# A change to a kernel

A Trainium2 kernel in raw Bass. Each change is traced through the code before it is run; then its result is given, and at the end why.

## The inputs

From the reference program:

~~~python
kernel_name = 'mk_pixart_resid_d2_seqx_r2_3b6e33'
~~~

The reference program's inputs, by name, type and shape:

~~~text
x: float32 [4, 2048, 512]
ctx_1024: float32 [4, 77, 512]
condB_tau: float32 [4]
fside_BxS2_0: float32 [4, 77]
L0_xcond_Wq: float32 [512, 512]
L0_xcond_bq: float32 [512]
L0_xcond_Wk: float32 [512, 512]
L0_xcond_bk: float32 [512]
L0_xcond_Wv: float32 [512, 512]
L0_xcond_bv: float32 [512]
L0_xcond_Wo: float32 [512, 512]
L0_xcond_bo: float32 [512]
L0_ffn_Win: float32 [512, 64]
L0_ffn_bin_: float32 [64]
L0_ffn_W1: float32 [64, 16]
L0_ffn_b1: float32 [64, 16]
L0_ffn_W2: float32 [64, 16]
L0_ffn_b2: float32 [64]
L0_ffn_Wout: float32 [64, 512]
L0_ffn_bout: float32 [512]
L1_xcond_Wq: float32 [512, 512]
L1_xcond_bq: float32 [512]
L1_xcond_Wk: float32 [512, 512]
L1_xcond_bk: float32 [512]
L1_xcond_Wv: float32 [512, 512]
L1_xcond_bv: float32 [512]
L1_xcond_Wo: float32 [512, 512]
L1_xcond_bo: float32 [512]
L1_ffn_ln_w: float32 [512]
L1_ffn_ln_b: float32 [512]
L1_ffn_Wqkv: float32 [1536, 512]
L1_ffn_Wout_l: float32 [512, 512]
L1_ffn_rt_q: float32 [1, 512]
L1_ffn_rt_kv: float32 [1, 512]
L1_ffn_gamma: float32 [512]
L1_ffn_Wq: float32 [512, 512]
L1_ffn_Wkv: float32 [1024, 512]
L1_ffn_Wout_h: float32 [512, 512]
L1_ffn_null_kv: float32 [2, 8, 64]
L1_ffn_null_q: float32 [512]
~~~

## The kernel

This version passes the check below. Parts that the changes do not touch are left out, as marked.

~~~python
import math
from contextlib import ExitStack
import concourse.bass as bass
from concourse import mybir
ALU = mybir.AluOpType
ACT = mybir.ActivationFunctionType
X = mybir.AxisListType.X
F = mybir.dt.float32
I32 = mybir.dt.int32
R = mybir.dt.float32r
B, S, D = 4, 2048, 512
NK = 77
NQ, NKV = 256, 512
NT = B * S // 128
NB = NT // 4
# ... lines 16 to 29 left out
class Banks:
    def __init__(self, pool):
        self.pool, self.turn, self.at, self.item = list(pool), 0, {}, {}
    def take(self, item):
        bank = self.pool[self.turn % len(self.pool)]
        self.turn += 1
        before = self.item.get(bank)
        self.item[bank], self.at[item] = item, bank
        return bank, before
# ... lines 39 to 50 left out
def mid(ap, n):
# ... lines 52 to 129 stand in the diff
        for k in range(19):
# ... lines 131 to 134 left out
def walk_b(prep=nothing, wl=nothing, scores=nothing, softexp=nothing, ptrans=nothing, pv=nothing, otrans=nothing,
           wo=nothing, loadxy=nothing, rt=nothing, gath=nothing, loadh=nothing):
# ... lines 137 to 145 left out
    for n in range(NT + 2):
        cur, p1, p2 = n < NT, 1 <= n <= NT, n >= 2
# ... lines 148 to 213 left out
def build(nc, a, out):
    PE, V, A, G, SY = nc.tensor, nc.vector, nc.scalar, nc.gpsimd, nc.sync
    Once.base.clear()
    pe, ve, ac, gp, sy = (Once(e) for e in (PE, V, A, G, SY))
    with ExitStack() as top:
        def sems(names):
            return [top.enter_context(nc.semaphore(s)) for s in names.split()]
# ... lines 221 to 239 left out
        def mms(outp, pairs):
            for i, (l, r) in enumerate(pairs):
                m = PE.matmul(outp, l, r, start=(i == 0), stop=(i == len(pairs) - 1))
            return m
        def mms3(outp, parts, first=True, final=True):
            for i, (lh, ll, rh, rl) in enumerate(parts):
                PE.matmul(outp, lh, rh, start=(first and i == 0), stop=False)
                PE.matmul(outp, lh, rl, start=False, stop=False)
                m = PE.matmul(outp, ll, rh, start=False, stop=(final and i == len(parts) - 1))
            return m
        def turn4(bank, src):
            for c in range(4):
                m = PE.transpose(ps[:, bank, 128 * c:128 * c + 128], src[:, 128 * c:128 * c + 128], ident[:, :])
            return m
        def quad(bank):
# ... lines 255 to 261 stand in the diff
        mvx = sb("mvx", [128, NT, 2])
        rsx = sb("rsx", [128, NT])
        comb = sb("comb", [128, NT])
# ... lines 265 to 267 left out
        xn = sb("xn", [128, 4, D])
# ... lines 269 to 271 left out
        at = arena("arena_x", 8192)
        xT = [at(f"xT{i}", 4096 * i, [128, 2, 4, D], R) for i in (0, 1)]
# ... lines 274 to 280 left out
        sb = alloc(pa)
        st, mv = sb("st", [128, 2, 4, 6]), sb("mv", [128, 2, 4, 2])
        vepsl, nm_, rs = sb("vepsl", [128, 2, 4]), sb("nm_", [128, 2, 4]), sb("rs", [128, 2, 4])
        Wq = [sb(f"Wq{i}", [128, 4, D], R) for i in (0, 1)]
        Wo = [sb(f"Wo{i}", [128, 4, D], R) for i in (0, 1)]
        Win = [sb(f"Win{i}", [128, 4, 128], R) for i in (0, 1)]
# ... lines 287 to 321 stand in the diff
        st_x3 = sems("st_x30 st_x31 st_x32 st_x33")
        pe_kv, pe_bias, pe_q, pe_s, pe_pt, pe_pv, pe_wo, pe_win, pe_wout = sems(
            "pe_kv pe_bias pe_q pe_s pe_pt pe_pv pe_wo pe_win pe_wout")
        pe_xt = sems("pe_xt0 pe_xt1")
        v_init, v_kv, v_feed, v_wlo, v_kb = sems("v_init v_kv v_feed v_wlo v_kb")
        v_eps, v_xlo = sems("v_eps0 v_eps1"), sems("v_xlo0 v_xlo1")
        v_sadd, v_max, v_den, v_olo, v_x, v_vx, v_sc, v_comb, v_acc, v_xf, v_bl = sems(
            "v_sadd v_max v_den v_olo v_x v_vx v_sc v_comb v_acc v_xf v_bl")
        a_whi, a_q, a_exp, a_pt, a_ohi, a_st, a_relu, a_zx = sems("a_whi a_q a_exp a_pt a_ohi a_st a_relu a_zx")
        a_ln, a_xhi = sems("a_ln0 a_ln1"), sems("a_xhi0 a_xhi1")
        g_chain, g_sub, g_norm, g_rx, g_cf = sems("g_chain g_sub g_norm g_rx g_cf")
# ... lines 333 to 339 stand in the diff
                 "xT": lambda s, u, t: (v_xlo[s], 4 * u + t + 1),
                 "Q": lambda u, c: (a_q, 4 * u + c + 1),
                 "win": lambda u: (a_st, u + 1),
                 "wout": lambda u, t: (v_xf, 4 * u + t + 1),
                 "S": lambda n, g: (v_sadd, 4 * n + g + 1),
                 "PT": lambda n, g: (a_pt, 4 * n + g + 1),
                 "PV": lambda n: (v_olo, n + 1),
                 "Wo": lambda n: (v_x, n + 1),
# ... lines 348 to 365 stand in the diff
            return n // 16
        def tensor_a():
            def setkv(L, k):
# ... lines 369 to 374 left out
                else:
# ... lines 376 to 378 left out
                    mms(ps[0:NK, p, :], [(ctxT[:, i, o:o + NK], wv[:, i, :]) for i in range(4)]).then_inc(pe_kv, 1)
            def turn(s, u, t):
                p = take("xT", s, u, t)
# ... lines 382 to 412 stand in the diff
                pe.wait_ge(a_q, 4 * u + 4)
                pe.wait_ge(v_kb, 4 * (kvi(n) + 1))
                mms(ps[:, p, 0:308], [(QT[:, u % 2, g, 128 * t:128 * t + 128],
                                       KB[kvi(n) % 2][:, g, :])]).then_inc(pe_s, 1)
            def ptrans(n, g):
# ... lines 418 to 423 left out
            def pv(n, f):
# ... lines 425 to 433 left out
            def wo(n):
                p = take("Wo", n)
                pe.wait_ge(v_olo, n + 1)
                pe.wait_ge(v_wlo, WO[n // NT])
                mms3(ps[:, p, :], [(OTp[0][:, n % 2, c, :], OTp[1][:, n % 2, c, :], Wo[0][:, c, :], Wo[1][:, c, :])
                                   for c in range(4)]).then_inc(pe_wo, 1)
            def wbias(k):
# ... lines 441 to 448 left out
                elif k == 9:
                    p = take("wbo")
                    pe.wait_ge(g_cf, 4)
                    mms(ps[:, p, :], [(cF[:, 128 * i:128 * i + 128], raw[:, i, 2 * D:3 * D])
                                      for i in range(4)]).then_inc(pe_bias, 1)
            for k in range(8):
# ... lines 455 to 464 stand in the diff
                    ve.wait_ge(pe_kv, 8 * L + k + 1)
                    ve.wait_ge(v_init, 2)
                    p = bank("K", L, k)
# ... lines 468 to 470 left out
                    m.then_inc(v_kv, 1)
                else:
                    b = k - 4
# ... lines 474 to 480 stand in the diff
                else:
                    ve.wait_ge(*x_loaded(u))
# ... lines 483 to 489 stand in the diff
                m.then_inc(v_chain, vc.up())
# ... lines 491 to 493 left out
                V.tensor_scalar(vepsl[:, s, :], mv[:, s, :, 1], 1e-5, None, ALU.add).then_inc(v_eps[s], 1)
            def low(s, u, t):
                ve.wait_ge(a_xhi[s], 4 * u + t + 1)
# ... lines 497 to 533 stand in the diff
                L, b = divmod(i, 4)
                ve.wait_ge(v_init, 1)
                ve.wait_ge(v_kv, 8 * L + 4)
                ve.wait_ge(pe_s, 64 * (i - 1))
# ... lines 538 to 552 stand in the diff
                ve.wait_ge(v_init, 3)
# ... lines 554 to 561 left out
            def norm(n):
                ve.wait_ge(a_exp, n + 1)
                V.tensor_reduce(dn[:, n % 2, :], Sb[:, n % 3, :].rearrange("p (h k) -> p h k", h=16), X,
# ... lines 565 to 575 stand in the diff
                ve.wait_ge(pe_wo, n + 1)
                ve.wait_ge(g_bias[0], n + 1)
                V.tensor_tensor(x, ps[:, bank("Wo", n), :], x, ALU.add).then_inc(v_x, 1)
# ... lines 579 to 587 left out
            def route(n):
                m = n - NT
                ve.wait_ge(a_zx, m + 1)
# ... lines 591 to 597 stand in the diff
                    ve.wait_ge(g_rx, m + 1)
                    V.tensor_tensor(comb[:, q], rsx[:, q], rsx[:, q], ALU.mult).then_inc(v_chain, vc.up())
# ... lines 600 to 603 left out
            def wbias(k):
# ... lines 605 to 609 left out
                elif k == 9:
                    ve.wait_ge(pe_bias, 4)
                    ve.wait_ge(g_bias[0], 2 * NT)
                    V.tensor_copy(bo[:, :], ps[:, bank("wbo"), :]).then_inc(v_bl, 1)
            V.memset(KB[0][:, :, :], 0.0)
# ... lines 615 to 621 stand in the diff
                setkv(0, k)
            for k in range(4):
                ve.wait_ge(a_whi, k + 1)
# ... lines 625 to 631 left out
            for k in range(4):
                ve.wait_ge(a_whi, k + 5)
                V.tensor_tensor(Wo[1][:, k, :], QT[:, 1, k, :], Wo[0][:, k, :].bitcast(F),
                                ALU.subtract).then_inc(v_wlo, 1)
            for k in range(4):
# ... lines 637 to 644 stand in the diff
                if s:
                    ac.wait_ge(v_x, 4 * u + t + 1)
# ... lines 647 to 709 stand in the diff
                if f:
# ... lines 711 to 722 stand in the diff
            A.dma_start(wk, a["wk1"]).then_inc(ld_wk, 16)
            ac.wait_ge(pe_kv, 8)
            A.dma_start(wv, a["wv1"]).then_inc(ld_wv, 16)
            ac.wait_ge(ld_wq, 16)
            for k in range(4):
                A.copy(Wq[0][:, k, :], QT[:, 0, k, :]).then_inc(a_whi, 1)
# ... lines 729 to 741 stand in the diff
                G.tensor_tensor(nm_[:, s, :], nm_[:, s, :], rs[:, s, :], ALU.mult).then_inc(g_nm[s], 1)
            def bias(s, u, t):
                row = cF if s else bo
# ... lines 745 to 764 stand in the diff
                    gp.wait_ge(v_max, n + 1)
                    G.tensor_tensor(sv, sv, last(mx[:, n % 2, :], NK), ALU.subtract).then_inc(g_sub, 1)
            def norm(n):
                sv = Sb[:, n % 3, :].rearrange("p (h k) -> p h k", h=16)
                gp.wait_ge(v_den, n + 1)
                G.tensor_tensor(sv, sv, last(dn[:, n % 2, :], NK), ALU.mult).then_inc(g_norm, 1)
            def wo(n):
# ... lines 772 to 777 left out
            def route(n):
# ... lines 779 to 785 left out
            def wbias(k):
                if k == 0:
                    gp.wait_ge(g_bias[1], NT)
                    for i in range(4):
                        G.tensor_copy(cF[:, 128 * i:128 * i + 128],
# ... lines 791 to 797 stand in the diff
                    sy.wait_ge(v_kv, 8 * L + k + 1)
                    SY.dma_start(Vd[L, k - 4], stage[:, :]).then_inc(st_V, 16)
            def kv(i, part):
# ... lines 801 to 804 left out
                sy.wait_ge(st_V, 64 * (L + 1))
                sy.wait_ge(pe_pv, 32 * (i - 1))
# ... lines 807 to 851 stand in the diff
                if n >= NT:
                    m = n - NT
                    sy.wait_ge(v_x, n + 1)
                    sy.wait_ge(st_x3[m % 4], 16 * (m // 4))
                    SY.dma_start(X3d[128 * m:128 * m + 128, :], x_of(n // 4)[:, n % 4, :]).then_inc(st_x3[m % 4], 16)
            def raws():
                sy.wait_ge(pe_q, 8 * NB)
                sy.wait_ge(pe_win, NB)
                for k in range(4):
                    SY.dma_start(raw[:, k, :], a["wqkv"][:, k, :]).then_inc(ld_raw, 16)
# ... lines 862 to 864 left out
            SY.dma_start(hh[0:NK, 0, :], a["bv0"]).then_inc(ld_ctx, 16)
            SY.dma_start(hh[0:NK, 1, :], a["bv1"]).then_inc(ld_ctx, 16)
            block(0)
# ... lines 868 to 882 stand in the diff
        vector_a()
# ... lines 884 to 888 left out
        at = arena("arena_w", 12288)
# ... lines 890 to 893 left out
        XH = at("XH", 8192, [128, 8, D])
        sb = alloc(top)
# ... lines 896 to 901 stand in the diff
        On = sb("OnB", [128, 2, D])
# ... lines 903 to 913 left out
        rout = sb("route", [128, 4, 128])
# ... lines 915 to 922 left out
        ld_w2, ld_h = sems("ld_w2 ld_h")
# ... lines 924 to 982 left out
        def tensor_b():
# ... lines 984 to 1018 left out
            def ptrans(n, q):
                p = take_b("PT", n, q)
                pe.wait_ge(ba_exp, n + 1)
                turn4(p, Sw[:, n % 2, 512 * q:512 * q + 512]).then_inc(b_pt, 1)
            def pv(n, p):
# ... lines 1024 to 1036 left out
                turn4(p, On[:, n % 2, :]).then_inc(b_ot, 1)
            def wo(n, part):
# ... lines 1039 to 1045 stand in the diff
                if part:
                    m.then_inc(b_wo, 1)
            def rt(k):
# ... lines 1049 to 1058 left out
                    m.then_inc(b_rt, 1)
                elif k < BITS - 2:
# ... lines 1061 to 1066 stand in the diff
                    p = take_b("rt", ITERS + k - BITS - 1)
                    pe.wait_ge(bv_z, 3 + ITERS - 1 + k - BITS)
# ... lines 1069 to 1082 left out
        def vector_b():
            def ln(n):
                ve.wait_ge(ld_xl[n % 6], 16 * (n // 6 + 1))
                ve.wait_ge(b_xt, n - 2)
                V.tensor_scalar(xn[:, n % 3, :], XL[:, n % 6, :], mvx[:, n, 0:1], comb[:, n:n + 1],
                                ALU.subtract, ALU.mult).then_inc(bv_ln, 1)
# ... lines 1089 to 1097 left out
                    V.tensor_tensor(xU[1][:, :, q], quad(bank_b("xT", n)), xU[0][:, :, q].bitcast(F),
                                    ALU.subtract).then_inc(bv_xlo, 1)
# ... lines 1100 to 1114 left out
            def scores(n, p):
                which = 1 if n % 16 == 0 else 2 if n % 16 == 15 else 0
                s = n % 2
# ... lines 1118 to 1124 stand in the diff
                if p:
# ... lines 1126 to 1128 left out
            def pv(n, p):
# ... lines 1130 to 1136 left out
            def wo(n, part):
                if part:
                    x = XY[:, n % 3, :]
                    ve.wait_ge(b_wo, n + 1)
                    ve.wait_ge(ld_xy[n % 3], 16 * (n // 3 + 1))
                    V.tensor_tensor(x, ps[:, bank_b("Wo", n), :], x, ALU.add).then_inc(bv_y, 1)
            def rt(k):
# ... lines 1144 to 1336 left out
            def ptrans(n, q):
                ac.wait_ge(b_pt, 4 * n + q + 1)
                ac.wait_ge(b_pv, 2 * n)
                A.copy(PU[:, 4 * q:4 * q + 4, :], quad(bank_b("PT", n, q))).then_inc(ba_pt, 1)
# ... lines 1341 to 1344 left out
            def softexp(n):
                ac.wait_ge(bg_sub, n + 1)
                A.activation(Sw[:, n % 2, :], Sw[:, n % 2, :], ACT.Exp).then_inc(ba_exp, 1)
# ... lines 1348 to 1360 left out
        def gpsimd_b():
# ... lines 1362 to 1381 left out
            def scores(n, p):
                if p:
                    sv = Sw[:, n % 2, :].rearrange("p (h n) -> p h n", h=8)
                    gp.wait_ge(bv_max, n + 1)
                    G.tensor_tensor(sv, sv, last(mw[:, n % 2, :], 256), ALU.subtract).then_inc(bg_sub, 1)
            def wo(n, part):
# ... lines 1388 to 1394 stand in the diff
            walk_b(prep=prep, scores=scores, wo=wo, gath=gath_g)
        def sync_b():
# ... lines 1397 to 1399 left out
            def prep(i, k):
                if k < 4 and 4 * i + k + 6 < NT:
                    load_xl(4 * i + k + 6)
# ... lines 1403 to 1406 left out
            def wo(n, part):
                if part:
                    sy.wait_ge(bv_y, n + 1)
                    SY.dma_start(Yd[128 * n:128 * n + 128, :], XY[:, n % 3, :]).then_inc(st_y[n % 3], 16)
                    sy.wait_ge(bg_yo, n + 1)
                    SY.dma_start(out[128 * n:128 * n + 128, :], yo[:, n % 2, :]).then_inc(st_o[n % 2], 16)
            def rt(k):
# ... lines 1414 to 1430 left out
                load_xl(n)
# ... lines 1432 to 1437 stand in the diff
            for k in range(2):
                sy.wait_ge(st_o[k], 16 * (NT // 2))
# ... lines 1440 to 1448 left out
        sb = alloc(pc)
# ... lines 1450 to 1582 left out
                    V.tensor_tensor(xh[1][:, :, q], quad(bank_c("xT", x)), xh[0][:, :, q].bitcast(F),
                                    ALU.subtract).then_inc(cv_xlo, 1)
# ... lines 1585 to 1602 left out
                V.tensor_reduce(m0[:, s, h:h + 1], ps[:, bank_c("S", m), :], X, ALU.max).then_inc(v_chain, vc.up())
# ... lines 1604 to 1623 left out
                V.tensor_tensor(o2, ps[:, bank_c("PV", x), 0:260].rearrange("p (h e) -> p h e", e=65), o2,
                                ALU.add).then_inc(cv_on2, 1)
# ... lines 1626 to 1640 left out
                V.scalar_tensor_tensor(oh[:, g % 2, :], ps[:, bank_c("Wo", g), :], fg[:, b % 3, qt:qt + 1],
                                       yg[:, b % 3, qt, :], ALU.mult, ALU.add).then_inc(c_fin, 1)
# ... lines 1643 to 1679 left out
            def wout(g):
                ac.wait_ge(c_ot, g + 1)
                ac.wait_ge(c_wo, g - 1)
                A.copy(OTh[0][:, g % 2, :, :], quad(bank_c("OT", g))).then_inc(ca_ohi, 1)
# ... lines 1684 to 1692 left out
            def wout(g):
                gp.wait_ge(c_fin, g + 1)
                G.indirect_dma_start(out, bass.IndirectOffsetOnAxis(idx[:, g:g + 1], 0), oh[:, g % 2, :],
                                     None).then_inc(sc[g % 2], 16)
# ... lines 1697 to 1750 left out
    cols = np.zeros((128, 16), np.float32)
# ... lines 1752 to 1790 left out
~~~

## The check

Each version is built for the chip and then run in the instruction-level simulator with its race detector on. The run must end, and the outputs must be finite and agree with the reference within bounds. A version can fail by a data race, a semaphore race, a deadlock, NaN or inf, wrong values, a read of memory that it has not written, or a refusal by the build. The simulator fills memory that was never written with NaN and refuses most reads of bytes that still belong to an earlier tile.

## Change 1, to the kernel above

~~~diff
--- before.py
+++ after.py
@@ -52,78 +52,85 @@
     return ap.unsqueeze(1).broadcast_to([ap.shape[0], n, ap.shape[1]])
 def nothing(*_):
     pass
-PREP = (0, 2, 4, 6, 8, 10, 12, 15, 17, 19, 21)
-LATE = (12, 13, 14, 15, 16, 17, 18, 19, 20, 21, 22)
-FEED = (0, 1, 2, 3, 4, 5, 6, 7, 8, 9, 10, 11, 12, 13, 14, 15, 16)
-def slot_a(z, prep, feed, kv, setkv, loadx, loadx19, new_q, new_o, raws, wbias):
+PREP = {"stats": (0,), "aggr": (1,), "rstd": (2,), "ln": (4, 5, 7, 9), "bias": (5, 6, 8, 10), "turn": (6, 8, 10, 12),
+        "low": (7, 9, 11, 13), "q": (16, 18, 20, 22)}
+FEED = {"stats": (0,), "aggr": (1,), "rstd": (2,), "ln": (4, 5, 7, 9), "bias": (5, 6, 8, 10), "turn": (6, 8, 10, 12),
+        "low": (7, 9, 11, 13), "win": (15,), "relu": (17, 19, 21, 23), "accu": (18, 20, 22, 24), "wout": (26, 27, 28, 29)}
+def slot_a(z, step):
     p, s = divmod(z, 24)
     if p == 0 and s < 8:
-        setkv(1, s)
-    if p == 15 and s < 4:
-        new_q(s)
-    if p == 16 and s == 14:
-        new_o()
-    if s == 9:
-        loadx(p)
-    if p == 17 and s == 18:
-        loadx19()
+        step("setkv", 1, s)
+    if p == 15 and s < 8:
+        step(("whi", "wlo")[s % 2], s // 2)
+    if p == 16 and 14 <= s < 18:
+        step("whi", 4 + s - 14)
+    if p == 16 and 15 <= s < 19:
+        step("wlo", 4 + s - 15)
+    if s == 21:
+        step("loadx", p)
     if p == 31:
         if s == 6:
-            raws()
+            step("raws")
         if 12 <= s < 22:
-            wbias(s - 12)
+            step("wbias", s - 12)
     if p < 31:
         if (p + 1) % 4 == 0 and s in (0, 3):
-            kv((p + 1) // 4, s // 3)
-        at = LATE if p in (15, 16, 17) else PREP
-        if s in at:
-            prep(p + 1, at.index(s))
-    f, s = divmod(z - 39, 24)
-    if 0 <= f < NB and s in FEED:
-        feed(f, FEED.index(s))
-def walk_a(scores=nothing, softexp=nothing, norm=nothing, ptrans=nothing, pv=nothing, wo=nothing, route=nothing,
-           prep=nothing, feed=nothing, kv=nothing, setkv=nothing, loadx=nothing, loadx19=nothing, new_q=nothing,
-           new_o=nothing, raws=nothing, wbias=nothing):
-    side = (prep, feed, kv, setkv, loadx, loadx19, new_q, new_o, raws, wbias)
-    kv(0, 0)
-    kv(0, 1)
-    for k in range(11):
-        prep(0, k)
+            step("kv", (p + 1) // 4, s // 3)
+        for name, at in PREP.items():
+            if s in at:
+                step(name, 0, p + 1, at.index(s))
+    for f in ((z - 39) // 24 - 1, (z - 39) // 24):
+        for name, at in FEED.items():
+            if 0 <= f < NB and z - 39 - 24 * f in at:
+                step(name, 1, f, at.index(z - 39 - 24 * f))
+def walk_a(**do):
+    def step(name, *key):
+        do.get(name, nothing)(*key)
+    step("kv", 0, 0)
+    step("kv", 0, 1)
+    for z in range(24):
+        for name, at in PREP.items():
+            if z in at:
+                step(name, 0, 0, at.index(z))
     for n in range(2 * NT + 4):
         cur, p1, p2, p3 = n < 2 * NT, 1 <= n <= 2 * NT, 2 <= n < 2 * NT + 2, 3 <= n < 2 * NT + 3
-        if n - 4 >= NT:
-            route(n - 4)
         if cur:
-            scores(n, 0)
-            scores(n, 1)
+            step("scores", n, 0)
+            step("scores", n, 1)
         if p1:
-            norm(n - 1)
+            step("softexp", n - 1)
+        if p3:
+            step("olo", n - 3)
         if p2:
-            ptrans(n - 2, 0)
+            step("ptrans", n - 2, 0)
         if cur:
-            scores(n, 2)
+            step("scores", n, 2)
         if p2:
-            ptrans(n - 2, 1)
+            step("ptrans", n - 2, 1)
         if cur:
-            scores(n, 3)
-        slot_a(6 * n, *side)
+            step("scores", n, 3)
+        if p1:
+            step("norm", n - 1)
+        slot_a(6 * n, step)
         if p2:
-            ptrans(n - 2, 2)
-        slot_a(6 * n + 1, *side)
+            step("ptrans", n - 2, 2)
+        slot_a(6 * n + 1, step)
         if p2:
-            ptrans(n - 2, 3)
+            step("ptrans", n - 2, 3)
         if p3:
-            wo(n - 3)
-        slot_a(6 * n + 2, *side)
+            step("wo", n - 3)
+        slot_a(6 * n + 2, step)
+        if 0 <= n - 4 - NT:
+            step("zrow", n - 4)
         if p2:
-            pv(n - 2, 0)
-        slot_a(6 * n + 3, *side)
+            step("pv", n - 2, 0)
+        slot_a(6 * n + 3, step)
         if p2:
-            pv(n - 2, 1)
-        if cur:
-            softexp(n)
-        slot_a(6 * n + 4, *side)
-        slot_a(6 * n + 5, *side)
+            step("pv", n - 2, 1)
+        slot_a(6 * n + 4, step)
+        if 0 <= n - 4 - NT:
+            step("route", n - 4)
+        slot_a(6 * n + 5, step)
 def slot_b(z, prep, gath):
     p, s = divmod(z, 16)
     if p + 1 < NB:
@@ -255,7 +262,7 @@
             return ps[:, bank, :].rearrange("p (c n) -> p c n", c=4)
         sb = alloc(top)
         ps = top.enter_context(nc.psum_tensor("ps", [128, 8, 512], F))
-        ident, grp, tri = sb("ident", [128, 128]), sb("grp", [128, 128]), sb("tri", [128, 128])
+        ident = sb("ident", [128, 128])
         mhalf = sb("mhalf", [128, 8])
         cols = sb("cols", [128, 16])
         scol = sb("scol", [128, 2, NT])
@@ -287,35 +294,35 @@
         OTp = [sb(f"OTp{i}", [128, 2, 4, 128], R) for i in (0, 1)]
         bq = sb("bq", [128, 2, 4])
         cF = sb("cF", [128, D])
-        rt_ = sb("rt", [128, 2, D])
         KT = [sb(f"KT{L}", [128, 4, B * NK]) for L in (0, 1)]
+        rt_ = KT[0][:, :, :].rearrange("p c n -> p (c n)")[:, 0:2 * D].rearrange("p (r d) -> p r d", r=2)
         KB = [sb(f"KB{s}", [128, 4, 4 * NK]) for s in (0, 1)]
         VS = sb("VS", [NK, 2, D])
         Wout = sb("Wout", [128, D])
         fcol = sb("fcol", [128, 32])
         dlt = sb("dlt", [128, B, NK])
-        XB = sb("XB", [128, 4, 4, D])
+        XB = sb("XB", [128, 5, 4, D])
         QT = sb("QT", [128, 2, 4, D])
         Sb = sb("Sb", [128, 3, 16 * NK])
         PT = sb("PT", [NK, 16, 128])
+        stage = PT[:, 0:4, :].rearrange("p c n -> p (c n)")
         mx, dn = sb("mx", [128, 2, 16]), sb("dn", [128, 2, 16])
         sTa = sb("sTa", [128, 3 * D])
         sT, junk, acc = (sTa[:, i * D:i * D + D] for i in (0, 1, 2))
-        stage = sb("vstage", [NK, D])
         hh = sb("hh", [128, 2, D])
-        zx = sb("zx", [128, D])
+        zx = xn[:, 2, :]
         sx = sb("sx", [128, 6])
         vx, nmx = sb("vx", [128, NT]), sb("nmx", [128, NT])
         kc = sb("kc", [128, 16])
         tau = kc[:, 12:16]
         ctxT = sTa[:, 0:4 * B * NK].rearrange("p (k n) -> p k n", k=4)
         b2t = sTa[0:64, 4 * B * NK:4 * B * NK + 128]
-        wk, wv = XB[:, 2, :, :], XB[:, 3, :, :]
-        win4 = zx[:, :].rearrange("p (k m) -> p k m", k=4)
+        wk, wv, spare = XB[:, 3, :, :], XB[:, 4, :, :], XB[:, NB % 5, :, :]
+        win4 = xn[:, 3, :].rearrange("p (k m) -> p k m", k=4)
         xin = a["x"].rearrange("(n t p) d -> n p t d", t=4, p=128)
         X2 = X2d.rearrange("(n t p) d -> n p t d", t=4, p=128)
         ld_ctx, ld_small, ld_wk, ld_wv, ld_wq, ld_wo, ld_win = sems("ld_ctx ld_small ld_wk ld_wv ld_wq ld_wo ld_win")
-        ld_x = sems("ld_x0 ld_x1 ld_x2 ld_x3")
+        ld_x = sems("ld_x0 ld_x1 ld_x2 ld_x3 ld_x4")
         ld_VS = sems("ld_VS0 ld_VS1")
         st_V, = sems("st_V")
         st_x2 = sems("st_x20 st_x21")
@@ -333,7 +340,8 @@
         g_nm, g_bias = sems("g_nm0 g_nm1"), sems("g_bias0 g_bias1")
         gc = Chain(g_chain)
         WQ, WO, WIN = (4, 16), (8, 20), 12
-        banks = Banks(range(8))
+        front, back = Banks(range(5)), Banks((5, 6, 7))
+        pool_a = {"S": front, "PT": front, "PV": front, "Wo": front}
         freed = {"K": lambda L, c: (v_kv, 8 * L + c + 1),
                  "V": lambda L, b: (v_kv, 8 * L + b + 5),
                  "b2": lambda: (v_feed, 3),
@@ -348,18 +356,18 @@
                  "wb": lambda k: (v_bl, k + 1),
                  "wbo": lambda: (v_bl, 3)}
         def take(kind, *key):
-            bank, before = banks.take((kind, *key))
+            bank, before = pool_a.get(kind, back).take((kind, *key))
             if before:
                 pe.wait_ge(*freed[before[0]](*before[1:]))
             return bank
         def bank(kind, *key):
-            return banks.at[kind, *key]
+            return pool_a.get(kind, back).at[kind, *key]
         def ring(u):
             return u if u < NB else u + 1
         def x_of(u):
-            return XB[:, ring(u) % 4, :, :]
+            return XB[:, ring(u) % 5, :, :]
         def x_loaded(u):
-            return ld_x[ring(u) % 4], 16 * (ring(u) // 4 + 1)
+            return ld_x[ring(u) % 5], 16 * (ring(u) // 5 + 1)
         def batch(n):
             return n % NT // 16
         def kvi(n):
@@ -382,31 +390,23 @@
                 pe.wait_ge(a_ln[s], 4 * u + t + 1)
                 pe.wait_ge(ld_ident, 16)
                 turn4(p, xn[:, 2 * s + t % 2, :]).then_inc(pe_xt[s], 1)
-            def prep(u, k):
-                if 3 <= k < 7:
-                    turn(0, u, k - 3)
-                elif k >= 7:
-                    c = k - 7
-                    p = take("Q", u, c)
-                    pe.wait_ge(v_xlo[0], 4 * u + 4)
-                    pe.wait_ge(v_wlo, WQ[u // NB])
-                    q = slice(128 * c, 128 * c + 128)
-                    mms3(ps[:, p, :], [(Wq[0][:, i, q], Wq[1][:, i, q], xT[0][:, 0, i, :], xT[1][:, 0, i, :])
-                                       for i in range(4)]).then_inc(pe_q, 1)
-            def feed(u, k):
-                if 3 <= k < 7:
-                    turn(1, u, k - 3)
-                elif k == 7:
-                    p = take("win", u)
-                    pe.wait_ge(v_xlo[1], 4 * u + 4)
-                    pe.wait_ge(v_wlo, WIN)
-                    mms3(ps[:, p, :], [(Win[0][:, i, :], Win[1][:, i, :], xT[0][:, 1, i, :], xT[1][:, 1, i, :])
-                                       for i in range(4)]).then_inc(pe_win, 1)
-                elif k >= 13:
-                    t = k - 13
-                    p = take("wout", u, t)
-                    pe.wait_ge(v_acc, 8 * (u + 1))
-                    mms(ps[:, p, :], [(acc[:, 128 * t:128 * t + 128], Wout[:, :])]).then_inc(pe_wout, 1)
+            def q(s, u, c):
+                p = take("Q", u, c)
+                pe.wait_ge(v_xlo[0], 4 * u + 4)
+                pe.wait_ge(v_wlo, WQ[u // NB])
+                k = slice(128 * c, 128 * c + 128)
+                mms3(ps[:, p, :], [(Wq[0][:, i, k], Wq[1][:, i, k], xT[0][:, 0, i, :], xT[1][:, 0, i, :])
+                                   for i in range(4)]).then_inc(pe_q, 1)
+            def win(s, u, t):
+                p = take("win", u)
+                pe.wait_ge(v_xlo[1], 4 * u + 4)
+                pe.wait_ge(v_wlo, WIN)
+                mms3(ps[:, p, :], [(Win[0][:, i, :], Win[1][:, i, :], xT[0][:, 1, i, :], xT[1][:, 1, i, :])
+                                   for i in range(4)]).then_inc(pe_win, 1)
+            def wout(s, u, t):
+                p = take("wout", u, t)
+                pe.wait_ge(v_acc, 8 * (u + 1))
+                mms(ps[:, p, :], [(acc[:, 128 * t:128 * t + 128], Wout[:, :])]).then_inc(pe_wout, 1)
             def scores(n, g):
                 u, t = divmod(n, 4)
                 p = take("S", n, g)
@@ -455,10 +455,9 @@
                 setkv(0, k)
             p = take("b2")
             pe.wait_ge(v_feed, 2)
-            pe.wait_ge(ld_small, 176)
+            pe.wait_ge(ld_small, 144)
             mms(ps[:, p, :], [(b2t[:, :], Wout[0:64, :])]).then_inc(pe_bias, 1)
-            walk_a(scores=scores, ptrans=ptrans, pv=pv, wo=wo, prep=prep, feed=feed, setkv=setkv,
-                   wbias=wbias)
+            walk_a(scores=scores, ptrans=ptrans, pv=pv, wo=wo, turn=turn, q=q, win=win, wout=wout, setkv=setkv, wbias=wbias)
         def vector_a():
             def setkv(L, k):
                 if k < 4:
@@ -474,7 +473,7 @@
                     ve.wait_ge(pe_kv, 8 * L + k + 1)
                     ve.wait_ge(st_V, 16 * (4 * L + b))
                     V.tensor_tensor(stage[:, :], ps[0:NK, bank("V", L, b), :], hh[0:NK, L, :], ALU.add).then_inc(v_kv, 1)
-            def stats(s, u):
+            def stats(s, u, t):
                 xb = x_of(u)
                 if s:
                     ve.wait_ge(v_x, 4 * u + 4)
@@ -483,7 +482,7 @@
                 for t in range(4):
                     m = V.bn_stats(st[:, s, t, :], xb[:, t, :])
                 m.then_inc(v_chain, vc.up())
-            def aggr(s, u):
+            def aggr(s, u, t):
                 ve.wait_ge(v_chain, vc.n)
                 for t in range(4):
                     m = V.bn_aggr(mv[:, s, t, :], st[:, s, t, :])
@@ -497,37 +496,22 @@
                 q = slice(128 * t, 128 * t + 128)
                 V.tensor_tensor(xT[1][:, s, :, q], quad(bank("xT", s, u, t)), xT[0][:, s, :, q].bitcast(F),
                                 ALU.subtract).then_inc(v_xlo[s], 1)
-            def prep(u, k):
-                if k == 0:
-                    stats(0, u)
-                elif k == 1:
-                    aggr(0, u)
-                elif 3 <= k < 7:
-                    low(0, u, k - 3)
-            def feed(u, k):
-                if k == 0:
-                    stats(1, u)
-                elif k == 1:
-                    aggr(1, u)
-                elif 3 <= k < 7:
-                    low(1, u, k - 3)
-                elif 8 <= k < 13:
-                    for j in range(max(1, 2 * (k - 8) - 1), 2 * (k - 8) + 1):
-                        ve.wait_ge(a_relu, 8 * u + j)
-                        h = hh[:, (j - 1) % 2, :]
-                        if j == 1:
-                            ve.wait_ge(pe_wout, 4 * u)
-                            V.tensor_scalar(acc, h, fcol[:, 16:17], None, ALU.mult).then_inc(v_acc, 1)
-                        else:
-                            ve.wait_ge(v_acc, 8 * u + j - 1)
-                            V.scalar_tensor_tensor(acc, h, fcol[:, 15 + j:16 + j], acc,
-                                                   ALU.mult, ALU.add).then_inc(v_acc, 1)
-                elif k >= 13:
-                    t = k - 13
-                    ve.wait_ge(pe_wout, 4 * u + t + 1)
-                    ve.wait_ge(g_bias[1], 4 * u + t + 1)
-                    x = x_of(u)[:, t, :]
-                    V.tensor_tensor(x, ps[:, bank("wout", u, t), :], x, ALU.add).then_inc(v_xf, 1)
+            def accu(s, u, k):
+                for j in (2 * k + 1, 2 * k + 2):
+                    ve.wait_ge(a_relu, 8 * u + j)
+                    h = hh[:, (j - 1) % 2, :]
+                    if j == 1:
+                        ve.wait_ge(pe_wout, 4 * u)
+                        V.tensor_scalar(acc, h, fcol[:, 16:17], None, ALU.mult).then_inc(v_acc, 1)
+                    else:
+                        ve.wait_ge(v_acc, 8 * u + j - 1)
+                        V.scalar_tensor_tensor(acc, h, fcol[:, 15 + j:16 + j], acc,
+                                               ALU.mult, ALU.add).then_inc(v_acc, 1)
+            def wout(s, u, t):
+                ve.wait_ge(pe_wout, 4 * u + t + 1)
+                ve.wait_ge(g_bias[1], 4 * u + t + 1)
+                x = x_of(u)[:, t, :]
+                V.tensor_tensor(x, ps[:, bank("wout", u, t), :], x, ALU.add).then_inc(v_xf, 1)
             def kv(i, part):
                 if part:
                     return
@@ -538,15 +522,11 @@
                 for k in range(4):
                     V.tensor_copy(KB[i % 2][32 * k:32 * k + 32, :, NK * k:NK * k + NK],
                                   KT[L][32 * k:32 * k + 32, :, NK * b:NK * b + NK]).then_inc(v_kb, 1)
-            def new_q(k):
+            def wlo(k):
+                w = (Wq, Wo)[k // 4]
                 ve.wait_ge(a_whi, 13 + k)
-                V.tensor_tensor(Wq[1][:, k, :], XB[:, 0, k, :], Wq[0][:, k, :].bitcast(F),
+                V.tensor_tensor(w[1][:, k % 4, :], spare[:, k % 4, :], w[0][:, k % 4, :].bitcast(F),
                                 ALU.subtract).then_inc(v_wlo, 1)
-            def new_o():
-                for k in range(4):
-                    ve.wait_ge(a_whi, 17 + k)
-                    V.tensor_tensor(Wo[1][:, k, :], XB[:, 0, k, :], Wo[0][:, k, :].bitcast(F),
-                                    ALU.subtract).then_inc(v_wlo, 1)
             def scores(n, g):
                 ve.wait_ge(pe_s, 4 * n + g + 1)
                 ve.wait_ge(pe_pt, 4 * (n - 2))
@@ -565,11 +545,10 @@
                                 ALU.add).then_inc(v_chain, vc.up())
                 ve.wait_ge(v_chain, vc.n)
                 V.reciprocal(dn[:, n % 2, :], dn[:, n % 2, :]).then_inc(v_den, 1)
-            def pv(n, f):
-                if f:
-                    ve.wait_ge(a_ohi, n + 1)
-                    V.tensor_tensor(OTp[1][:, n % 2, :, :], quad(bank("PV", n)), OTp[0][:, n % 2, :, :].bitcast(F),
-                                    ALU.subtract).then_inc(v_olo, 1)
+            def olo(n):
+                ve.wait_ge(a_ohi, n + 1)
+                V.tensor_tensor(OTp[1][:, n % 2, :, :], quad(bank("PV", n)), OTp[0][:, n % 2, :, :].bitcast(F),
+                                ALU.subtract).then_inc(v_olo, 1)
             def wo(n):
                 u, t = divmod(n, 4)
                 x = x_of(u)[:, t, :]
@@ -591,7 +570,7 @@
                 ve.wait_ge(ld_win, 32)
                 for r in range(2):
                     ve.wait_ge(v_sc, 2 * m + r)
-                    V.tensor_tensor_reduce(junk[:, :], zx[:, :], rt_[:, r, :], 1.0, 0.0, ALU.mult, ALU.add,
+                    V.tensor_tensor_reduce(junk[:, :], zx, rt_[:, r, :], 1.0, 0.0, ALU.mult, ALU.add,
                                            scol[:, r, m:m + 1]).then_inc(v_sc, 1)
                 if m % 4 == 3:
                     q = slice(m - 3, m + 1)
@@ -615,7 +594,7 @@
             V.memset(KB[1][:, :, :], 0.0).then_inc(v_init, 1)
             ve.wait_ge(ld_ctx, 64)
             V.tensor_scalar(kc[:, 12:16], kc[:, 8:12], ISQ, None, ALU.mult).then_inc(v_init, 1)
-            ve.wait_ge(ld_small, 176)
+            ve.wait_ge(ld_small, 144)
             V.tensor_scalar(dlt[:, :, :], dlt[:, :, :], ISQ, None, ALU.mult).then_inc(v_init, 1)
             ve.wait_ge(v_init, 1)
             for k in range(8):
@@ -637,8 +616,8 @@
                 ve.wait_ge(a_whi, k + 9)
                 V.tensor_tensor(Win[1][:, k, :], win4[:, k, :], Win[0][:, k, :].bitcast(F),
                                 ALU.subtract).then_inc(v_wlo, 1)
-            walk_a(scores=scores, norm=norm, pv=pv, wo=wo, route=route, prep=prep, feed=feed, kv=kv, setkv=setkv,
-                   new_q=new_q, new_o=new_o, wbias=wbias)
+            walk_a(scores=scores, norm=norm, olo=olo, wo=wo, route=route, stats=stats, aggr=aggr, low=low, accu=accu,
+                   wout=wout, kv=kv, setkv=setkv, wlo=wlo, wbias=wbias)
         def scalar_a():
             def ln(s, u, t):
                 ac.wait_ge(g_nm[s], u + 1)
@@ -647,63 +626,52 @@
                 else:
                     ac.wait_ge(*x_loaded(u))
                 ac.wait_ge(pe_xt[s], 4 * u + t - 1)
+                if s:
+                    ac.wait_ge(v_wlo, WIN)
                 A.activation(xn[:, 2 * s + t % 2, :], x_of(u)[:, t, :], ACT.Identity, bias=nm_[:, s, t:t + 1],
                              scale=rs[:, s, t:t + 1]).then_inc(a_ln[s], 1)
             def turn(s, u, t):
-                if t < 3:
-                    ln(s, u, t + 1)
                 ac.wait_ge(pe_xt[s], 4 * u + t + 1)
                 if s:
                     ac.wait_ge(pe_win, u)
                 else:
                     ac.wait_ge(pe_q, 4 * u)
                 A.copy(xT[0][:, s, :, 128 * t:128 * t + 128], quad(bank("xT", s, u, t))).then_inc(a_xhi[s], 1)
-            def prep(u, k):
-                if k == 2:
-                    ln(0, u, 0)
-                elif 3 <= k < 7:
-                    turn(0, u, k - 3)
-                elif k >= 7:
-                    c = k - 7
-                    ac.wait_ge(pe_q, 4 * u + c + 1)
-                    ac.wait_ge(pe_s, 16 * (u - 1))
-                    ac.wait_ge(ld_small, 176)
-                    if u < 2:
-                        ac.wait_ge(v_wlo, WO[0])
-                    A.activation(QT[:, u % 2, c, :], ps[:, bank("Q", u, c), :], ACT.Identity,
-                                 bias=bq[:, u // NB, c:c + 1]).then_inc(a_q, 1)
-            def feed(u, k):
-                if k == 2:
-                    ln(1, u, 0)
-                elif 3 <= k < 7:
-                    turn(1, u, k - 3)
-                elif k == 7:
-                    ac.wait_ge(pe_win, u + 1)
-                    ac.wait_ge(pe_kv, 16)
-                    A.copy(sT, ps[:, bank("win", u), :]).then_inc(a_st, 1)
-                elif 8 <= k < 13:
-                    ac.wait_ge(a_st, u + 1)
-                    ac.wait_ge(v_feed, 2)
-                    ac.wait_ge(v_kv, 16)
-                    for j in range(max(0, 2 * (k - 8) - 1), min(2 * (k - 8) + 1, 8)):
-                        ac.wait_ge(v_acc, 8 * u + j - 1)
-                        A.activation(hh[:, j % 2, :], sT, ACT.Relu, bias=fcol[:, 8 + j:9 + j],
-                                     scale=fcol[:, j:j + 1]).then_inc(a_relu, 1)
-            def new_q(k):
-                ac.wait_ge(ld_x[0], 80)
-                ac.wait_ge(pe_q, 4 * NB)
-                A.copy(Wq[0][:, k, :], XB[:, 0, k, :]).then_inc(a_whi, 1)
-            def new_o():
-                ac.wait_ge(ld_wo, 32)
-                ac.wait_ge(pe_wo, NT)
-                for k in range(4):
-                    A.copy(Wo[0][:, k, :], XB[:, 0, k, :]).then_inc(a_whi, 1)
+            def q(s, u, c):
+                ac.wait_ge(pe_q, 4 * u + c + 1)
+                ac.wait_ge(pe_s, 16 * (u - 1))
+                ac.wait_ge(ld_small, 144)
+                if u < 2:
+                    ac.wait_ge(v_wlo, WO[0])
+                A.activation(QT[:, u % 2, c, :], ps[:, bank("Q", u, c), :], ACT.Identity,
+                             bias=bq[:, u // NB, c:c + 1]).then_inc(a_q, 1)
+            def win(s, u, t):
+                ac.wait_ge(pe_win, u + 1)
+                ac.wait_ge(pe_kv, 16)
+                A.copy(sT, ps[:, bank("win", u), :]).then_inc(a_st, 1)
+            def relu(s, u, k):
+                ac.wait_ge(a_st, u + 1)
+                ac.wait_ge(v_feed, 2)
+                ac.wait_ge(v_kv, 16)
+                for j in (2 * k, 2 * k + 1):
+                    ac.wait_ge(v_acc, 8 * u + j - 1)
+                    A.activation(hh[:, j % 2, :], sT, ACT.Relu, bias=fcol[:, 8 + j:9 + j],
+                                 scale=fcol[:, j:j + 1]).then_inc(a_relu, 1)
+            def whi(k):
+                if k < 4:
+                    ac.wait_ge(ld_x[NB % 5], 16 * (NB // 5 + 1))
+                    ac.wait_ge(pe_q, 4 * NB)
+                else:
+                    ac.wait_ge(ld_wo, 32)
+                    ac.wait_ge(pe_wo, NT)
+                A.copy((Wq, Wo)[k // 4][0][:, k % 4, :], spare[:, k % 4, :]).then_inc(a_whi, 1)
             def softexp(n):
                 ac.wait_ge(g_sub, n + 1)
                 A.activation(Sb[:, n % 3, :], Sb[:, n % 3, :], ACT.Exp).then_inc(a_exp, 1)
             def ptrans(n, g):
                 ac.wait_ge(pe_pt, 4 * n + g + 1)
                 ac.wait_ge(pe_pv, 2 * (n - 1) + g // 2 + 1)
+                ac.wait_ge(st_V, 128)
                 A.copy(PT[:, 4 * g:4 * g + 4, :],
                        ps[0:NK, bank("PT", n, g), :].rearrange("p (c n) -> p c n", c=4)).then_inc(a_pt, 1)
             def pv(n, f):
@@ -711,12 +679,14 @@
                     ac.wait_ge(pe_pv, 2 * n + 2)
                     ac.wait_ge(pe_wo, n - 1)
                     A.copy(OTp[0][:, n % 2, :, :], quad(bank("PV", n))).then_inc(a_ohi, 1)
-            def route(n):
+            def zrow(n):
                 m = n - NT
                 ac.wait_ge(g_rx, m + 1)
                 ac.wait_ge(v_sc, 2 * m)
-                A.activation(zx[:, :], x_of(n // 4)[:, n % 4, :], ACT.Identity, bias=nmx[:, m:m + 1],
+                ac.wait_ge(pe_xt[1], NT)
+                A.activation(zx, x_of(n // 4)[:, n % 4, :], ACT.Identity, bias=nmx[:, m:m + 1],
                              scale=rsx[:, m:m + 1]).then_inc(a_zx, 1)
+            A.preload_act_table_set("natural_log_exp_and_others")
             A.dma_start(wk, a["wk0"]).then_inc(ld_wk, 16)
             A.dma_start(wv, a["wv0"]).then_inc(ld_wv, 16)
             ac.wait_ge(pe_kv, 4)
@@ -729,13 +699,12 @@
             ac.wait_ge(ld_wo, 16)
             for k in range(4):
                 A.copy(Wo[0][:, k, :], QT[:, 1, k, :]).then_inc(a_whi, 1)
-            ac.wait_ge(ld_win, 32)
+            ac.wait_ge(ld_win, 16)
             for k in range(4):
                 A.copy(Win[0][:, k, :], win4[:, k, :]).then_inc(a_whi, 1)
-            walk_a(softexp=softexp, ptrans=ptrans, pv=pv, route=route, prep=prep, feed=feed, new_q=new_q,
-                   new_o=new_o)
+            walk_a(softexp=softexp, ptrans=ptrans, pv=pv, zrow=zrow, ln=ln, turn=turn, q=q, win=win, relu=relu, whi=whi)
         def gpsimd_a():
-            def aggr(s, u):
+            def rstd(s, u, t):
                 gp.wait_ge(v_eps[s], u + 1)
                 G.tensor_tensor(rs[:, s, :], vepsl[:, s, :], mhalf[:, 0:4], ALU.pow).then_inc(g_chain, gc.up())
                 gp.wait_ge(g_chain, gc.n)
@@ -745,20 +714,11 @@
                 if s:
                     gp.wait_ge(v_feed, 3)
                 else:
-                    gp.wait_ge(ld_small, 176)
+                    gp.wait_ge(ld_small, 144)
                     gp.wait_ge(ld_wq, 16 * (u // NB + 1))
                 gp.wait_ge(a_ln[s], 4 * u + t + 1)
                 x = x_of(u)[:, t, :]
                 G.tensor_tensor(x, x, row[:, :], ALU.add).then_inc(g_bias[s], 1)
-            def some(s, u, k):
-                if k == 1:
-                    aggr(s, u)
-                elif 2 <= k < 6:
-                    bias(s, u, k - 2)
-            def prep(u, k):
-                some(0, u, k)
-            def feed(u, k):
-                some(1, u, k)
             def scores(n, g):
                 if g == 3:
                     sv = Sb[:, n % 3, :].rearrange("p (h k) -> p h k", h=16)
@@ -791,7 +751,7 @@
                                       lnwb[:, 4 + i:5 + i].broadcast_to([128, 128])).then_inc(g_cf, 1)
             G.memset(mhalf[:, :], -0.5).then_inc(g_chain, gc.up())
             gp.wait_ge(g_chain, gc.n)
-            walk_a(scores=scores, norm=norm, wo=wo, route=route, prep=prep, feed=feed, wbias=wbias)
+            walk_a(scores=scores, norm=norm, wo=wo, route=route, rstd=rstd, bias=bias, wbias=wbias)
         def sync_a():
             def setkv(L, k):
                 if k >= 4:
@@ -807,45 +767,44 @@
                 SY.dma_start(VS[:, s, :], Vd[L, b]).then_inc(ld_VS[s], 16)
             def block(u):
                 if u < NB:
-                    SY.dma_start(x_of(u), xin[u]).then_inc(ld_x[ring(u) % 4], 16)
+                    SY.dma_start(x_of(u), xin[u]).then_inc(ld_x[ring(u) % 5], 16)
                 else:
                     sy.wait_ge(st_x2[u % 2], 16 * ((u - NB) // 2 + 1))
-                    SY.dma_start(x_of(u), X2[u - NB]).then_inc(ld_x[ring(u) % 4], 16)
+                    SY.dma_start(x_of(u), X2[u - NB]).then_inc(ld_x[ring(u) % 5], 16)
             def loadx(p):
                 if p == 0:
                     sy.wait_ge(pe_kv, 12)
-                    block(2)
+                    block(3)
                 elif p == 1:
                     sy.wait_ge(pe_kv, 16)
-                    block(3)
-                elif p < 14:
-                    sy.wait_ge(st_x2[p % 2], 16 * ((p - 2) // 2 + 1))
-                    block(p + 2)
-                elif p == 14:
-                    sy.wait_ge(st_x2[0], 16 * 7)
-                    SY.dma_start(XB[:, 0, :, :], a["wq1"]).then_inc(ld_x[0], 16)
+                    block(4)
                 elif p < 18:
                     sy.wait_ge(st_x2[p % 2], 16 * ((p - 2) // 2 + 1))
-                    block(p + 1)
-                elif p < 30:
+                    if p == 13:
+                        SY.dma_start(spare, a["wq1"]).then_inc(ld_x[NB % 5], 16)
+                    else:
+                        block(p + 3 if p < 13 else p + 2)
+                    if p == 17:
+                        sy.wait_ge(v_wlo, WO[1])
+                        block(20)
+                        sy.wait_ge(v_kb, 16)
+                        SY.dma_start(rt_, a["rt"]).then_inc(ld_win, 16)
+                elif p < 29:
                     done_x(p - 2)
-                    block(p + 2)
-            def loadx19():
-                sy.wait_ge(v_wlo, WO[1])
-                block(19)
+                    block(p + 3)
             def done_x(u):
                 sy.wait_ge(a_zx, 4 * (u - NB) + 4)
                 for t in range(4):
                     m = 4 * (u - NB) + t
                     sy.wait_ge(st_x3[t], 16 * (m // 4 + 1))
-            def new_q(k):
+            def wlo(k):
                 if k == 3:
                     sy.wait_ge(v_wlo, WQ[1])
-                    SY.dma_start(XB[:, 0, :, :], a["wo1"]).then_inc(ld_wo, 16)
+                    SY.dma_start(spare, a["wo1"]).then_inc(ld_wo, 16)
                     sy.wait_ge(g_bias[0], NT)
                     SY.dma_start(bo[:, :], a["bo1"]).then_inc(ld_wq, 16)
-            def feed(u, k):
-                if k == 16:
+            def wout(s, u, t):
+                if t == 3:
                     sy.wait_ge(v_xf, 4 * u + 4)
                     SY.dma_start(X2[u], x_of(u)).then_inc(st_x2[u % 2], 16)
             def wo(n):
@@ -868,15 +827,15 @@
             SY.dma_start(QT[:, 0, :, :], a["wq0"]).then_inc(ld_wq, 16)
             for dst, src in ((bq[:, :, :], "bq"), (fcol[:, :], "fcol"), (Wout[:, :], "wout"), (cF[:, :], "bout"),
                              (bo[:, :], "bo0"), (dlt[:, :, :], "delta"), (lnwb[:, :], "lnwb"), (gam[:, :], "gam"),
-                             (grp[:, :], "c_grp"), (tri[:, :], "c_tri"), (cols[:, :], "cols")):
+                             (cols[:, :], "cols")):
                 SY.dma_start(dst, a[src]).then_inc(ld_small, 16)
             SY.dma_start(QT[:, 1, :, :], a["wo0"]).then_inc(ld_wo, 16)
             block(1)
             SY.dma_start(win4, a["win"]).then_inc(ld_win, 16)
-            SY.dma_start(rt_[:, :, :], a["rt"]).then_inc(ld_win, 16)
+            block(2)
             for k in range(8):
                 setkv(0, k)
-            walk_a(wo=wo, feed=feed, kv=kv, setkv=setkv, loadx=loadx, loadx19=loadx19, new_q=new_q, raws=raws)
+            walk_a(wo=wo, wout=wout, kv=kv, setkv=setkv, loadx=loadx, wlo=wlo, raws=raws)
             for i in range(4):
                 sy.wait_ge(st_x3[i], 16 * NB)
         tensor_a()
@@ -896,6 +855,7 @@
         fg, ss = sb("fg", [128, 3, 6]), sb("ss", [128, 3, 8])
         sth, mvh, rsh = sb("sth", [128, 6, 6]), sb("mvh", [128, 6, 2]), sb("rsh", [128, 6])
         half = sb("half", [128, 8])
+        grp, tri = sb("grp", [128, 128]), sb("tri", [128, 128])
         pb = ExitStack()
         sb = alloc(pb)
         OT = sb("OT", [128, 2, 4, 128])
@@ -1039,7 +999,7 @@
                 if part == 0:
                     take_b("Wo", n)
                     pe.wait_ge(ba_ot, n + 1)
-                    pe.wait_ge(ld_w2, 48)
+                    pe.wait_ge(ld_w2, 80)
                 p = bank_b("Wo", n)
                 for c in (2 * part, 2 * part + 1):
                     m = PE.matmul(ps[:, p, :], OT[:, n % 2, c, :], Wlo[:, c, :], start=(c == 0), stop=(c == 3))
@@ -1061,6 +1021,7 @@
                     it, part_ = lse(k)
                     if part_ == 2:
                         p = take_b("rt", it)
+                        pe.wait_ge(ld_w2, 80)
                         pe.wait_ge(ba_e, it)
                         PE.matmul(ps[:, p, 0:1], grp[:, :], part, start=True, stop=True).then_inc(b_rt, 1)
                 elif BITS < k < BITS + 31:
@@ -1118,7 +1079,7 @@
                 b0 = bank_b("S", n, p)
                 ve.wait_ge(b_s, 2 * n + p + 1)
                 ve.wait_ge(b_pt, 4 * (n - 1))
-                ve.wait_ge(ld_w2, 48)
+                ve.wait_ge(ld_w2, 80)
                 V.tensor_tensor(Sw[:, s, 1024 * p:1024 * p + 1024].rearrange("p (j n) -> p j n", j=4),
                                 ps[:, b0:b0 + 2, :].rearrange("p b (k n) -> p (b k) n", k=2),
                                 mid(msk[:, which, :], 4), ALU.add).then_inc(bv_sadd, 1)
@@ -1388,7 +1349,7 @@
                 if part:
                     gp.wait_ge(bv_y, n + 1)
                     gp.wait_ge(st_o[n % 2], 16 * (n // 2))
-                    gp.wait_ge(ld_w2, 48)
+                    gp.wait_ge(ld_w2, 80)
                     G.tensor_tensor(yo[:, n % 2, :], XY[:, n % 3, :], nulq[:, :], ALU.add).then_inc(bg_yo, 1)
             G.memset(half[:, :], 0.5)
             G.memset(VU[:, :, :, :], 1.0).then_inc(bg_one, 1)
@@ -1432,6 +1393,8 @@
             SY.dma_start(Wlo[:, :, :], a["wlo"]).then_inc(ld_w2, 16)
             SY.dma_start(msk[:, :, :], a["c_mask"]).then_inc(ld_w2, 16)
             SY.dma_start(nulq[:, :], a["nulq"]).then_inc(ld_w2, 16)
+            SY.dma_start(grp[:, :], a["c_grp"]).then_inc(ld_w2, 16)
+            SY.dma_start(tri[:, :], a["c_tri"]).then_inc(ld_w2, 16)
             walk_b(prep=prep, loadxy=loadxy, wo=wo, rt=rt, loadh=loadh)
             for k in range(3):
                 sy.wait_ge(st_y[k], 16 * ((NT - 1 - k) // 3 + 1))
~~~

### Trace

1. The diff in order.
- Schedule: PREP/FEED become named tables; `walk_a` dispatches by name; `softexp` and `norm` move, and `olo`, `zrow` and `route` become steps. `loadx` moves to s == 21 and `loadx19` goes.
- `grp`, `tri` leave phase a's allocation.
- Buffers: `rt_` lies in `KT[0]`, `stage` in `PT`, `zx` in `xn[:, 2]`, `win4` in `xn[:, 3]`; `XB` has 5 slots, `wk`/`wv` slots 3 and 4, `spare` slot 1; `ld_x` has 5 semaphores.
- PSUM: `front` banks 0-4 for S, PT, PV, Wo; `back` banks 5-7 for the rest.
- `ring(u) % 5`; tensor functions `q`, `win`, `wout`; `ld_small` 176 becomes 144.
- Vector: `accu`, `wout`, `wlo`, `olo`; `route` reads the new `zx`, `rt_`.
- Scalar: `ln` standalone with a `v_wlo` wait; `q`, `win`, `relu`, `whi`; `st_V` wait in `ptrans`; `zrow`; table preload; `ld_win` 16.
- GpSimd: `rstd`, `bias`.
- Sync: new block loads, `rt` DMA at p == 17, `block(2)` early.
- Phase b: `grp`, `tri` allocated and loaded, `ld_w2` 80.

2. Counts. The small list had 11 entries and now has 9: 9*16 = 144, which matches every changed wait. `ld_w2` gains two DMAs: 48 + 32 = 80; the grp matmul gains that wait. These close.

3. Does the five-slot ring keep its counts? Blocks 0, 1, 2 go to slots 0, 1, 2, while 3 and 4 hold `wk`, `wv`. `block(3)` waits `pe_kv` 12 (the last K of layer 1) and `block(4)` waits 16. At p = 13 the wait is `st_x2[1] >= 16*(11//2+1) = 96`, so block 11 is stored; slot 1 held 1, 6, 11 and takes `wq1` as its fourth load, 64 = `16 * (NB // 5 + 1)`. At p = 14 `block(16)` has ring 17, slot 2, which held block 12; the wait is `st_x2[0] >= 112`, block 12. At p = 17 `block(19)` has ring 20, slot 0, last held by 15. `block(20)` has ring 21, slot 1, after `v_wlo` 20. `x_loaded(20)` is 16*(21//5+1) = 80: loads 1, 6, 11, wq1, 20. At p = 18 `done_x(16)` guards slot 2 for ring 22. All of these agree.

4. Is `stage` in `PT` overwritten early? The last V store of layer 1 brings `st_V` to 8*16 = 128. The first PT write waits `ac.wait_ge(st_V, 128)`, and a full DMA count means that the data has been read and has landed. `setkv(1, 7)` sits at z = 7 in n = 1, ahead of `ptrans(0, 0)` in n = 2, so that wait can be met.

5. Is `win4` in `xn[:, 3]` safe? The s = 1 rows are written only by `ln(1, ...)`, behind `v_wlo >= WIN` = 12, which follows all four Win low copies. The high copies precede them through `a_whi`. It closes.

6. Can `zx` in `xn[:, 2]` be reached? `zrow(64)` runs at n = 68, after slot z = 410, and waits `pe_xt[1] >= 64`. That is `turn(1, 15, 3)` at z = 39 + 360 + 12 = 411 on the tensor engine. Could the tensor engine need scalar work behind `zrow`? Its `a_ln` operand comes from z = 408. In the `back` pool the takes run 405 (turn 0), 406 (Q), 407, 409, 411, so turn 3 takes the Q bank, freed by the scalar `q` of z = 406. `pv(66, 0)` needs PT copies issued before slot 410. Nothing visible needs the scalar engine past `zrow`, so this closes.

7. `rt_` in `KT[0]`. It holds 1024 of 1232 floats per partition. Its readers are the four `kv` copies with L = 0, i = 0 to 3, four increments each, so `sy.wait_ge(v_kb, 16)` covers them; the last, i = 3, comes at p = 11. No overwrite hazard appears. Who waits for the load? Vector `route`: `ve.wait_ge(a_zx, m + 1)` followed by the unconditional `ve.wait_ge(ld_win, 32)`. `ld_win` now gets 16 from `win4` at the start and 16 only from the `rt` DMA in `loadx(17)`.

8. When can `loadx(17)` issue? `slot_a` calls it at s = 21, z = 17*24 + 21 = 429. It begins with `sy.wait_ge(st_x2[1], 16 * ((17 - 2) // 2 + 1))` = 128. Odd blocks 1, 3, ..., 15 are eight stores, so 128 needs the store of block 15. Sync issues that in its `wout` step with t == 3, after `sy.wait_ge(v_xf, 64)`.

9. When does the vector engine give `v_xf` 64? `wout(1, 15, 3)` has offset 29: z = 39 + 360 + 29 = 428. The loop does reach it: (428 - 39)//24 = 16, so f = 15 is the first candidate, with offset 29. The four steps sit at z = 425 to 428.

10. When does the vector engine reach the first `route`? `if 0 <= n - 4 - NT` is true first at n = 68, and the step stands after `slot_a(6 * n + 4)` = 412 and before slot 413. So `route(64)` comes before z = 425 in the vector stream. The Trainium skill's PSUM page says the VectorE queue is strict FIFO, and the wait is in the engine's own program, so `wout(1, 15, t)` cannot go around it.

11. Could another increment complete `ld_win`? The initial `rt_` DMA has become `block(2)`. The printed increments of `ld_win` are two: `win4` and the `rt` DMA at p == 17. The semaphore therefore stays at 16. Could an earlier p issue it? No, the code is under `if p == 17`, and sync meets its own `wout` for block 15 at z = 428 first.

12. The cycle: vector at `route(64)` needs `ld_win` 32; sync needs `v_xf` 64 before the block 15 store and before the `rt` load; `v_xf` 64 comes from vector code 16 slots behind `route(64)`. The cycle holds whatever the timings are.

13. Other places, briefly. A bank take waits on `freed` of its previous item in its own pool, and the two pools share no bank, so the split leaves no unordered PSUM pair visible. `whi` and `wlo` use `a_whi` 13 to 20, matching `13 + k`. `wo1` lands in `spare` after `v_wlo` 16, and the high copies wait `ld_wo` 32. The table preload is an added call whose builder rules the Trainium skill does not state.

14. Weighing: the memory reuse closes at the lines named, and no race was found before n = 68. The circular wait over `ld_win` is certain on every schedule and stops phase a before any output is written. The forecast is a deadlock at the first `route`.

Verdict before the run: it deadlocks (chance of passing: 3 in 100).

### Result

The version deadlocked.

~~~text
DeadlockException: Deadlock detected!
simulate(): machine quiescent with 40 timeline(s) still parked — deadlock:
  core 0 I-13658: parked on SemWait { wait: SyncWait { sync_type: semaphore, id: 111, ant_name: Some("ld_win"), wait_mode: sem_ge_imm, wait_value: Some(32), wait_reg: None }, receive_overhead_ns: 7 }
  core 0 I-17937: parked on SemWait { wait: SyncWait { sync_type: semaphore, id: 130, ant_name: Some("pe_pt"), wait_mode: sem_ge_imm, wait_value: Some(270), wait_reg: None }, receive_overhead_ns: 8 }
  core 0 I-19952: parked on SemWait { wait: SyncWait { sync_type: semaphore, id: 147, ant_name: Some("v_max"), wait_mode: sem_ge_imm, wait_value: Some(70), wait_reg: None }, receive_overhead_ns: 35 }
[cut]
~~~

## Trying a fix

Steps 7 to 12 found this fault: `ld_win` parked at 32 is the vector engine in `route(64)`; `pe_pt` 270 is scalar `ptrans(67, 1)` and `v_max` 70 is GpSimd `scores(69, 3)`, both starved behind it. The `rt` load must leave `p == 17` for a slot after `kv(3, 0)`.

~~~diff
--- before.py
+++ after.py
@@ -783,4 +783,6 @@
                     if p == 13:
                         SY.dma_start(spare, a["wq1"]).then_inc(ld_x[NB % 5], 16)
+                        sy.wait_ge(v_kb, 16)
+                        SY.dma_start(rt_, a["rt"]).then_inc(ld_win, 16)
                     else:
                         block(p + 3 if p < 13 else p + 2)
@@ -788,6 +790,4 @@
                         sy.wait_ge(v_wlo, WO[1])
                         block(20)
-                        sy.wait_ge(v_kb, 16)
-                        SY.dma_start(rt_, a["rt"]).then_inc(ld_win, 16)
                 elif p < 29:
                     done_x(p - 2)
~~~

At `p == 13` sync stands at z = 333, past vector `kv(3, 0)` at z = 264 and before `route(64)` at z = 412. The `v_kb` 16 wait still guards `KT[0]`, and `ld_win` still totals 32, with its second increment ordered after the scalar wait for 16. No space changes. The remaining risk is a later fault that the deadlock hid, above all where phase b loads `grp` and `tri` over phase a memory. Chance of passing: 77 in 100.

The patched version passed the check.

The patched version passed in the simulator and was not run on a chip. The run confirms that the patch cures the deadlock and that no later fault shows in phase b. It gives up nothing of the change: the load still reuses `KT[0]`. "must leave `p == 17` for a slot after `kv(3, 0)`" is too strong: `sy.wait_ge(v_kb, 16)` supplies that order, so a slightly earlier slot would do if nothing that leads to `v_kb` 16 needs sync work behind that wait. A separate buffer loaded early would also break the cycle, if space for it were given up elsewhere.

## Why change 1 failed

The rule: a wait must not need an increment whose issue depends on work that the waiting engine does later in its own program. It comes from the code and the message.

In the first kernel the `rt` load stood in sync's opening list, into its own buffer, so nothing of the vector engine's late slots came ahead of it. A chip would hang too: the skill's hang page names unsatisfiable semaphore waits as a cause. Not run.

The trace in hindsight. The forecast was right. Step 12 decided it, on the counts of steps 7 to 11, and the message confirms it. Step 5 says too much: `zrow` also writes `xn[:, 2]`, one of the s = 1 rows. `win4` lies in row 3, which `zrow` does not touch, so that step's conclusion stands.

The patched version keeps the `PT`, `xn` and `KT[0]` overlays, the five-slot ring, the bank split and the table preload, so the simulator settles steps 3 to 6 and the preload doubt of step 13 for the check, not for the chip. Step 13's bank claim leaned on parts left out, such as the tensor engine's `pv` and the start of its `wbias`.

To carry over. When a load is moved later to reuse a buffer, find the first wait whose count includes that load and check that nothing ahead of the load on its queue needs work that the waiting engine issues after that wait.
